# A change to a kernel

A Trainium2 kernel in Tile for eight cores. Each change is traced through the code before it is run; then its result is given, and at the end why.

## The inputs

From the reference program:

~~~python
kernel_name = 'mk_prb_d1_jaxref_r8_33caee'
~~~

The reference program's inputs, by name, type and shape, before any split over the cores:

~~~text
L0_attn_x: bfloat16 [1, 2048, 128]
L0_attn_Wq: bfloat16 [128, 128]
L0_attn_bq: bfloat16 [128]
L0_attn_Wk: bfloat16 [128, 128]
L0_attn_bk: bfloat16 [128]
L0_attn_Wv: bfloat16 [128, 128]
L0_attn_bv: bfloat16 [128]
L0_attn_Wo: bfloat16 [128, 128]
L0_attn_bo: bfloat16 [128]
L0_attn_U: bfloat16 [8, 8]
L0_attn_V: bfloat16 [8, 8]
L0_ffn_Wqkv: bfloat16 [6, 128, 3072]
L0_ffn_q_scale: bfloat16 [6, 64]
L0_ffn_k_scale: bfloat16 [6, 64]
L0_ffn_Wo: bfloat16 [6, 1024, 128]
L0_ffn_ln_g: bfloat16 [6, 128]
L0_ffn_ln_b: bfloat16 [6, 128]
L0_ffn_W1: bfloat16 [6, 128, 682]
L0_ffn_b1: bfloat16 [6, 682]
L0_ffn_W2: bfloat16 [6, 341, 128]
L0_ffn_b2: bfloat16 [6, 128]
~~~

## The kernel

This version passes the check below.

~~~python
import numpy as np
import ml_dtypes
from concourse import mybir
import concourse.bass as bass
F32 = mybir.dt.float32
BF = mybir.dt.bfloat16
I32 = mybir.dt.int32
AF = mybir.ActivationFunctionType
ALU = mybir.AluOpType
AX = mybir.AxisListType
PSUM = bass.MemoryType.PSUM
GRP = [list(range(8))]
NEG = -1.0e30
NL = 6
ORDER0 = "bbbbbsbsbsh" "aaaabbbbaabbhaabbhaa" "BhassaBBshaBsaasBBsAsBAsBAsBsAAsAAsAAsssss"
ORDER = ("bbbbMMbMbMbMh" "aaaaEbbEbbEaaEbbEhaaEbbEhEaaE"
         "BEhaEaBMBEhaMBEaaMBEBMAEBMAEBMAEBMAEAMAEAMAAEM")
FORDER = "ffMfMfMfEfE"
_SH = ("core_a", "core_b", "hbm")
def input_shard_spec():
    return {
        "L0_attn_Wq": (_SH, None),
        "L0_attn_bq": (_SH,),
        "L0_attn_Wk": (_SH, None),
        "L0_attn_bk": (_SH,),
        "L0_attn_Wv": (_SH, None),
    }
class _Pack:
    def __init__(self):
        self.n = 0
        self.parts = []
        self.loc = {}
    def add(self, name, arr):
        arr = np.asarray(arr, np.float32)
        full = np.zeros((128, arr.shape[1]), np.float32)
        full[: arr.shape[0]] = arr
        self.loc[name] = (self.n, arr.shape[1])
        self.parts.append(full)
        self.n += arr.shape[1]
    def array(self):
        return np.concatenate(self.parts, 1)
def _consts():
    b = _Pack()
    p = np.arange(128)
    b.add("ident", np.eye(128))
    q = p % 32
    kk = np.arange(64)
    ok = (kk[None] >= q[:, None]) & (kk[None] <= q[:, None] + 32)
    b.add("maskS", np.where(ok, 0.0, NEG))
    b.add("cmat", np.eye(128) - 1.0 / 128)
    b.add("ones", np.ones((128, 2)) / 128.0)
    b.add("bones", np.stack([p < 64, p >= 64], 1))
    R = np.zeros((8, 128))
    R[p % 8, p] = 1
    b.add("R", R)
    b.add("bmask", (p[:, None] // 8) == (np.arange(128)[None] // 8))
    bm2 = np.zeros((16, 4, 3, 8))
    for g in range(4):
        if g % 2 == 0:
            bm2[g * 4:g * 4 + 8, g] = 1
    b.add("bm2", bm2.reshape(16, -1))
    f = _Pack()
    half = np.arange(0, 64, 2.0)
    inv = 1.0 / 10000.0 ** (half / 64)
    base = (half + 25.6) / 89.6
    base = np.concatenate([base, base])
    inv = np.concatenate([inv, inv])
    sgn = np.where(np.arange(64) < 32, -1.0, 1.0)
    tb = np.zeros((128, 3, 4, 64))
    for t in range(3):
        pos = (p + 128 * t) if t < 2 else (p % 32 - 32)
        ang = pos[:, None] * inv[None]
        sc = base[None] ** (pos[:, None] / 16.0)
        tb[:, t, 0] = np.cos(ang) * sc * 8.0
        tb[:, t, 1] = np.cos(ang) / sc
        tb[:, t, 2] = sgn * np.sin(ang) * sc * 8.0
        tb[:, t, 3] = sgn * np.sin(ang) / sc
    f.add("tb", tb.reshape(128, -1))
    r = p % 32
    nm = np.zeros((128, 4))
    nm[:, 0] = np.where((r >= 17) & (r < 25), -1.0, 0.0)
    nm[:, 1] = np.where((r >= 9) & (r < 17), -1.0, 0.0)
    nm[:, 2] = (r == 0)
    f.add("nm", nm)
    cores = []
    for c in range(8):
        k = _Pack()
        okc = ok.copy()
        if c == 0:
            okc[:32, :32] = False
        k.add("maskS0", np.where(okc, 0.0, NEG))
        sx = np.zeros((128, 8, 128))
        if c > 0:
            sx[:, c - 1] = np.eye(128)
        k.add("selx", sx.reshape(128, -1))
        k.add("flag", np.full((128, 2), float(c > 0)))
        cores.append(k.array())
    return b, f, k.loc, np.stack(cores)
def kernel(tc, ins, outs):
    nc = tc.nc
    V, S, G, T = nc.vector, nc.scalar, nc.gpsimd, nc.tensor
    x = ins["L0_attn_x"][0]
    out = outs[0][0]
    bp, fp, kloc, karr = _consts()
    bt = nc.inline_tensor(bp.array().astype(ml_dtypes.bfloat16), name="cst_b")
    ft = nc.inline_tensor(fp.array().astype(np.float32), name="cst_f")
    idt = nc.inline_tensor(np.eye(128).astype(np.float32), name="cst_i")
    kt = nc.inline_tensor(karr.astype(ml_dtypes.bfloat16), name="cst_k")
    pid = nc.partition_id()
    prv = (pid + 7) % 8
    from contextlib import ExitStack
    with ExitStack() as es:
        es.enter_context(tc.manual_schedule(engines={mybir.EngineType.PE}))
        cp = es.enter_context(tc.tile_pool(name="cst", bufs=1))
        wp = es.enter_context(tc.tile_pool(name="wts", bufs=1))
        sp = es.enter_context(tc.tile_pool(name="work", bufs=2))
        sp1 = es.enter_context(tc.tile_pool(name="work1", bufs=1))
        ap_ = es.enter_context(tc.tile_pool(name="awork", bufs=2))
        pb = es.enter_context(tc.tile_pool(name="psb", bufs=4, space=PSUM))
        pa = es.enter_context(tc.tile_pool(name="psa", bufs=1, space=PSUM))
        def bank(nm):
            return pb.tile([128, 512], F32, name=nm, tag="b")
        def bankb(nm):
            return pb.tile([128, 1024], BF, name=nm, tag="b")
        cb = cp.tile([128, bp.n], BF, name="cb")
        cf = cp.tile([128, fp.n], F32, name="cf")
        ck = cp.tile([128, karr.shape[2]], BF, name="ck")
        xo = cp.tile([128, 2, 128], BF, name="xo")
        xh = cp.tile([64, 128], BF, name="xh")
        xo2 = cp.tile([128, 2, 128], BF, name="xo2")
        idf = cp.tile([128, 128], F32, name="idf")
        nc.sync.dma_start(out=xo[:], in_=x[bass.ds(pid * 256, 256), :].rearrange("(t p) c -> p t c", p=128))
        nc.sync.dma_start(out=xh[:], in_=x[bass.ds(prv * 256 + 192, 64), :])
        nc.scalar.dma_start(out=idf[:], in_=idt[:, :])
        nc.scalar.dma_start(out=cb[:], in_=bt[:, :])
        def C(n, rows=128):
            o, w = bp.loc[n]
            return cb[0:rows, o:o + w]
        def CF(n, rows=128):
            o, w = fp.loc[n]
            return cf[0:rows, o:o + w]
        def CK(n):
            o, w = kloc[n]
            return ck[:, o:o + w]
        ident, identf = C("ident"), idf[:]
        Wqkv = [wp.tile([128, 3072], BF, name=f"wqkv{l}", tag="wqkv", bufs=2) for l in range(NL)]
        Wo = [wp.tile([128, 8, 128], BF, name=f"wo{l}") for l in range(NL)]
        W1 = [wp.tile([128, 682], BF, name=f"w1{l}") for l in range(NL)]
        W2 = [wp.tile([128, 3, 128], BF, name=f"w2{l}") for l in range(NL)]
        cols = wp.tile([128, 12, NL], BF, name="cols")
        sct = wp.tile([128, NL, 2, 64], BF, name="sct")
        ZQ = [wp.tile([128, 2, 512], BF, name=f"ZQ{g}") for g in range(4)]
        zv = wp.tile([128, 16, 2, 128], BF, name="zv")
        G.memset(cols[:], 0.0)
        G.memset(zv[:], 0.0)
        G.memset(zv[:, :, 0, 8:9], 1.0)
        G.memset(zv[:, :, 1, 40:41], 1.0)
        for g in range(4):
            G.memset(ZQ[g][0:64, 1, :], 0.0)
            G.memset(ZQ[g][64:128, 0, :], 0.0)
        SZ = [128, 128, 85]
        def load_w(l):
            if l == 0:
                for c in (0, 1, 2):
                    nc.sync.dma_start(out=Wqkv[l][:, c * 1024:c * 1024 + 1024], in_=ins["L0_ffn_Wqkv"][l, :, c * 1024:c * 1024 + 1024])
            else:
                nc.sync.dma_start(out=Wqkv[l][:], in_=ins["L0_ffn_Wqkv"][l])
        def load_r(l):
            nc.sync.dma_start(out=Wo[l][:], in_=ins["L0_ffn_Wo"][l].rearrange("(c p) o -> p c o", p=128))
            nc.sync.dma_start(out=W1[l][:], in_=ins["L0_ffn_W1"][l])
            nc.sync.dma_start(out=W2[l][:, 0:2, :], in_=ins["L0_ffn_W2"][l, 0:256, :].rearrange("(c p) o -> p c o", p=128))
            nc.sync.dma_start(out=W2[l][0:85, 2, :], in_=ins["L0_ffn_W2"][l, 256:341, :])
        def load_small():
            for j, n in ((0, "q"), (1, "k")):
                src = ins[f"L0_ffn_{n}_scale"][:, :].unsqueeze(0)
                nc.sync.dma_start(out=sct[:, :, j, :], in_=src.to_broadcast([128, NL, 64]))
        def load_cols():
            for i in range(2):
                for c in range(3):
                    o = 341 * i + 128 * c
                    nc.sync.dma_start(out=cols[0:SZ[c], 3 * i + c, :], in_=ins["L0_ffn_b1"][:, o:o + SZ[c]].rearrange("l p -> p l"))
            for i, n in enumerate(("ln_g", "ln_b", "b2")):
                nc.sync.dma_start(out=cols[:, 6 + i, :], in_=ins["L0_ffn_" + n].rearrange("l p -> p l"))
        wq = wp.tile([16, 3, 128], BF, name="wq")
        bqk = wp.tile([16, 2], BF, name="bqk")
        uv = wp.tile([8, 2, 8], BF, name="uv")
        wof = wp.tile([128, 128], BF, name="wof")
        bcol = wp.tile([128, 2], BF, name="bcol")
        def load_a():
            for i, n in enumerate(("Wq", "Wk", "Wv")):
                nc.scalar.dma_start(out=wq[:, i, :], in_=ins["L0_attn_" + n][:, :])
            nc.scalar.dma_start(out=bqk[:, 0:1], in_=ins["L0_attn_bq"][:].unsqueeze(1))
            nc.scalar.dma_start(out=bqk[:, 1:2], in_=ins["L0_attn_bk"][:].unsqueeze(1))
            nc.scalar.dma_start(out=uv[:, 0, :], in_=ins["L0_attn_U"][:, :])
            nc.scalar.dma_start(out=uv[:, 1, :], in_=ins["L0_attn_V"][:, :])
        def load_a2():
            nc.sync.dma_start(out=wof[:], in_=ins["L0_attn_Wo"][:, :])
            nc.sync.dma_start(out=bcol[:, 0:1], in_=ins["L0_attn_bv"][:].unsqueeze(1))
            nc.sync.dma_start(out=bcol[:, 1:2], in_=ins["L0_attn_bo"][:].unsqueeze(1))
        load_w(0)
        nc.sync.dma_start(out=cf[:], in_=ft[:, :])
        nc.sync.dma_start(out=ck[:], in_=kt[bass.ds(pid, 1)].rearrange("o p f -> (o p) f"))
        load_small()
        load_a()
        load_r(0)
        load_w(1)
        load_cols()
        load_a2()
        for l in range(1, NL):
            load_r(l)
        for l in range(2, NL):
            load_w(l)
        nc.sync.dma_start(out=xo2[:], in_=x[bass.ds(pid * 256, 256), :].rearrange("(p t) c -> p t c", t=2))
        def rsqrt(dst, s, np_, n, nm, tg="", E=None):
            E = V
            y = sp.tile([128, n], F32, name=f"rsy{nm}", tag=f"rsy{n}{tg}")
            t = sp.tile([128, n], F32, name=f"rst{nm}", tag=f"rst{n}{tg}")
            E.tensor_scalar(y[0:np_].bitcast(I32), s.bitcast(I32), -0.5, float(0x5F3759DF), op0=ALU.mult, op1=ALU.add)
            if E is G:
                for i in range(2):
                    G.tensor_tensor(t[0:np_], y[0:np_], y[0:np_], op=ALU.mult)
                    G.tensor_tensor(t[0:np_], t[0:np_], s, op=ALU.mult)
                    G.tensor_scalar(t[0:np_], t[0:np_], -0.5, 1.5, op0=ALU.mult, op1=ALU.add)
                    G.tensor_tensor(dst if i == 1 else y[0:np_], t[0:np_], y[0:np_], op=ALU.mult)
                return
            for i in range(2):
                E.scalar_tensor_tensor(t[0:np_], y[0:np_], -0.5, y[0:np_], op0=ALU.mult, op1=ALU.mult)
                E.tensor_tensor(t[0:np_], t[0:np_], s, op=ALU.mult)
                E.scalar_tensor_tensor(dst if i == 1 else y[0:np_], t[0:np_], 1.5, y[0:np_], op0=ALU.add, op1=ALU.mult)
        def ln_tok(src, np_, n, dst, nm):
            mv = sp.tile([128, n, 2], F32, name=f"mv{nm}", tag=f"mv{nm}")
            st = sp.tile([128, n, 6], F32, name=f"st{nm}", tag=f"st{nm}")
            for i in range(n):
                V.bn_stats(st[0:np_, i, :], src[0:np_, i, :])
                V.bn_aggr(mv[0:np_, i, :], st[0:np_, i, :])
            ve = sp.tile([128, n], F32, name=f"ve{nm}", tag=f"ve{nm}")
            rs = sp.tile([128, n], F32, name=f"rr{nm}", tag=f"rr{nm}")
            V.tensor_scalar(ve[0:np_], mv[0:np_, :, 1], 1e-5, None, op0=ALU.add)
            rsqrt(rs[0:np_], ve[0:np_], np_, n, nm, nm, V)
            for i in range(n):
                V.tensor_scalar(dst[0:np_, i, :], src[0:np_, i, :], mv[0:np_, i, 0:1], rs[0:np_, i:i + 1], op0=ALU.subtract, op1=ALU.mult)
        wmt = cp.tile([128, 512], BF, name="wmt")
        V.memset(wmt[:], 1.0)
        def warm(n, after=None):
            with ExitStack() as ws:
                ws.enter_context(tc.high_priority(-3000))
                wb = pa.tile([128, 512], F32, name="wb", tag="ax", bufs=3)
                for _ in range(n):
                    T.matmul(wb[:], wmt[:, 0:128], wmt[:], start=True, stop=True)
        warm(14)
        xno = cp.tile([128, 2, 128], F32, name="xno")
        ln_tok(xo, 128, 2, xno, "o")
        xhv = xh[:].unsqueeze(1)
        xnh = cp.tile([64, 1, 128], F32, name="xnh")
        ln_tok(xhv, 64, 1, xnh, "h")
        xT = sp.tile([128, 256], F32, name="xT0", tag="xT")
        p0 = bank("p0")
        for t in range(2):
            T.transpose(p0[:, t * 128:t * 128 + 128], xno[:, t, :], identf)
        warm(6, T.transpose(p0[:, 256:320], xnh[:, 0, :], idf[0:64, 0:64]).ins)
        V.tensor_copy(xT[:], p0[:, 0:256])
        flag = cp.tile([128, 1], F32, name="flagf")
        V.tensor_copy(flag[:], CK("flag")[:, 0:1])
        hx0 = sp.tile([128, 34], F32, name="hx0")
        V.tensor_scalar(hx0[:, 0:33], p0[:, 256 + 31:256 + 64], flag[:], None, op0=ALU.mult)
        xg = wp.tile([128, 8, 512], BF, name="xg")
        xs_ = cp.tile([128, 512], BF, name="xhl")
        V.tensor_copy(xs_[:, 0:256], p0[:, 0:256])
        V.tensor_tensor(xs_[:, 256:512], p0[:, 0:256], xs_[:, 0:256], op=ALU.subtract)
        with tc.collective(replica_groups=GRP, shared_outs=[xg[:]], sems=1) as cc:
            (recv,) = cc.sems
            cc.remote_dma_broadcast_einops(xg[:], xs_[:], remote_sem=recv, repeat="R p f -> S p R f")
            cc.wait_inc(recv, 16, acquire=[xg[:]])
        colf = cp.tile([128, 12, NL], F32, name="colf")
        b1f = cp.tile([128, 6, NL], F32, name="b1f")
        tabs = []
        for l in range(NL):
            tb = wp.tile([128, 3, 4, 64], BF, name=f"tb{l}")
            E = V if l == 0 else G
            tbc = CF("tb").rearrange("p (t j c) -> p t j c", t=3, j=4)
            E.tensor_tensor(tb[:, :, 0:2, :], tbc[:, :, 0:2, :], sct[:, l].unsqueeze(1).to_broadcast([128, 3, 2, 64]), op=ALU.mult)
            for i in range(2):
                E.tensor_tensor(tb[:, :, 2:4, 32 * i:32 * i + 32], tbc[:, :, 2:4, 32 * i:32 * i + 32],
                                sct[:, l, :, 32 - 32 * i:64 - 32 * i].unsqueeze(1).to_broadcast([128, 3, 2, 32]), op=ALU.mult)
            tabs.append(tb)
        def prep_b1():
            V.tensor_copy(colf[:], cols[:])
            V.tensor_copy(b1f[:], colf[:, 0:6, :])
            b1p = bank("b1p")
            for l in range(NL):
                for i in range(6):
                    off = 341 * (i // 3) + 128 * (i % 3)
                    n = SZ[i % 3]
                    T.matmul(b1p[0:n, l * 6 + i:l * 6 + i + 1], W1[l][:, off:off + n], cols[:, 7, l:l + 1], start=True, stop=True)
            for i in range(6):
                n = SZ[i % 3]
                pv_ = b1p[0:n, 0:36].rearrange("p (l i) -> p l i", l=NL)[:, :, i]
                V.tensor_tensor(b1f[0:n, i, :], pv_, colf[0:n, i, :], op=ALU.add)
        def exchange(mine, n, nm):
            return exchange_b(exchange_a(mine, n, nm), n, nm)
        def exchange_a(mine, n, nm):
            ev = sp.tile([128, 8, n], BF, name=f"ev{nm}", tag=f"ev{n}")
            with tc.collective(replica_groups=GRP, shared_outs=[ev[:]], sems=1) as cc:
                (recv,) = cc.sems
                cc.remote_dma_broadcast_einops(ev[:], mine[:], remote_sem=recv, repeat="R p f -> S p R f")
                cc.wait_inc(recv, 16, acquire=[ev[:]])
            return ev
        def exchange_b(ev, n, nm):
            hx = bank(f"hx{nm}")
            sx = CK("selx").rearrange("p (r c) -> p r c", r=8)
            for r in range(8):
                gate[nm[0]] = T.matmul(hx[:, 0:n], sx[:, r, :], ev[:, r, :], start=(r == 0), stop=(r == 7)).ins
            return hx
        def abank(nm):
            return pa.tile([128, 512], F32, name=nm, tag="ax", bufs=3)
        def amax(nm):
            return pa.tile([128, 512], F32, name=nm, tag="ax", bufs=3)
        wu = sp1.tile([128, 128], BF, name="wu")
        bvf = sp1.tile([128, 2], F32, name="bvf")
        YN = wp.tile([128, 16, 16], BF, name="YN")
        ZK = wp.tile([128, 2048], BF, name="ZK")
        BU = sp1.tile([128, 16, 8], BF, name="BU")
        BV = sp1.tile([128, 16, 8], BF, name="BV")
        def a_setup():
            pr = abank("prep")
            T.matmul(pr[:, 0:16], C("R", 8), uv[:].rearrange("p a b -> p (a b)"), start=True, stop=True)
            rep = sp1.tile([128, 2, 8], BF, name="rep")
            V.tensor_copy(rep[:], pr[:, 0:16].rearrange("p (a b) -> p a b", a=2))
            bm = C("bmask").rearrange("p (h r) -> p h r", h=16)
            V.tensor_tensor(BU[:], bm, rep[:, 0, :].unsqueeze(1).to_broadcast([128, 16, 8]), op=ALU.mult)
            V.tensor_tensor(BV[:], bm, rep[:, 1, :].unsqueeze(1).to_broadcast([128, 16, 8]), op=ALU.mult)
            BV2 = sp1.tile([16, 4, 32], BF, name="BV2")
            V.memset(BV2[:], 0.0)
            V.tensor_tensor(BV2[:, :, 1:25].rearrange("p g (i r) -> p g i r", i=3),
                            C("bm2", 16).rearrange("p (g i r) -> p g i r", g=4, i=3),
                            rep[0:16, 1, :].unsqueeze(1).unsqueeze(1).to_broadcast([16, 4, 3, 8]), op=ALU.mult)
            BV2f = BV2[:].rearrange("p g r -> p (g r)")
            yield
            pr2 = abank("prep2")
            T.matmul(pr2[:, 0:128], wq[:, 0, :], BV2f, start=True, stop=True)
            T.matmul(pr2[:, 128:256], wq[:, 1, :], BV2f, start=True, stop=True)
            T.matmul(pr2[:, 256:272], wq[:, 2, :], BV[0:16, 0:2, :].rearrange("p h r -> p (h r)"), start=True, stop=True)
            T.matmul(pr2[:, 280:281], BV2f, bqk[:, 0:1], start=True, stop=True)
            T.matmul(pr2[:, 281:282], BV2f, bqk[:, 1:2], start=True, stop=True)
            wz = sp1.tile([128, 2, 272], BF, name="wz")
            V.tensor_copy(wz[:, 0, :], pr2[:, 0:272])
            V.tensor_tensor(wz[:, 1, :], pr2[:, 0:272], wz[:, 0, :], op=ALU.subtract)
            zb = sp1.tile([128, 2], F32, name="zb")
            sq8 = float(1.0 / np.sqrt(np.float32(8.0)))
            V.tensor_scalar(zb[:, 0:1], pr2[:, 280:281], sq8, None, op0=ALU.mult)
            V.tensor_tensor(zb[:, 1:2], pr2[:, 281:282], CF("nm")[:, 2:3], op=ALU.add)
            yield
            for g in range(4):
                gs = slice(g * 512, g * 512 + 512)
                xhi_g = xg[:, 2 * g:2 * g + 2, 0:256]
                xlo_g = xg[:, 2 * g:2 * g + 2, 256:512]
                for qk in range(2):
                    pz = abank("pz")[:]
                    wsl = slice(qk * 128, qk * 128 + 128)
                    T.matmul(pz, wz[:, 0, wsl], xhi_g, start=True, stop=False)
                    T.matmul(pz, wz[:, 1, wsl], xhi_g, start=False, stop=False)
                    T.matmul(pz, wz[:, 0, wsl], xlo_g, start=False, stop=True)
                    zf = ap_.tile([128, 512], F32, name=f"zf{qk}{g}", tag="zf", bufs=1)
                    S.activation(zf[:], pz, AF.Identity, bias=zb[:, qk:qk + 1], scale=(sq8 if qk == 0 else 1.0))
                    zh = ap_.tile([128, 512], BF, name=f"zh{qk}{g}", tag="zh", bufs=1)
                    S.activation(zh[:], pz, AF.Identity, bias=zb[:, qk:qk + 1], scale=(sq8 if qk == 0 else 1.0))
                    if qk == 0:
                        for h in range(2):
                            r = slice(64 * h, 64 * h + 64)
                            V.scalar_tensor_tensor(ZQ[g][r, h, :], zh[r, :], CF("nm")[r, qk:qk + 1], zf[r, :], op0=ALU.mult, op1=ALU.add)
                    else:
                        V.scalar_tensor_tensor(ZK[:, gs], zh[:], CF("nm")[:, qk:qk + 1], zf[:], op0=ALU.mult, op1=ALU.add)
                yield
            pvz = abank("pvz")
            for t in range(16):
                T.matmul(pvz[:, t * 16:t * 16 + 16], xg[:, t // 2, (t % 2) * 128:(t % 2) * 128 + 128], wz[:, 0, 256:272], start=True, stop=True)
            for h in range(2):
                V.tensor_copy(zv[:, :, h, 32 * h:32 * h + 8], pvz[:, 0:256].rearrange("p (t h r) -> p t h r", t=16, h=2)[:, :, h])
            yield
        def a_oproj():
            pw1 = abank("pw1")
            pwt = pw1[:].bitcast(BF)
            T.transpose(pwt[:, 0:128], wof[:], ident)
            woT = sp1.tile([128, 128], BF, name="woT")
            V.tensor_copy(woT[:], pwt[:, 0:128])
            yield
            pw2 = abank("pw2")
            T.matmul(pw2[:, 0:128], BU[:].rearrange("p h r -> p (h r)"), woT[:], start=True, stop=True)
            T.matmul(pw2[:, 128:129], BV[:].rearrange("p h r -> p (h r)"), bcol[:, 0:1], start=True, stop=True)
            T.matmul(pw2[:, 129:130], ident, bcol[:, 1:2], start=True, stop=True)
            V.tensor_copy(wu[:], pw2[:, 0:128])
            V.tensor_copy(bvf[:, 0:1], pw2[:, 128:129])
            V.tensor_copy(bvf[:, 1:2], pw2[:, 129:130])
            yield
        nmbs = {}
        def a_pass1(qc):
            mp = ap_.tile([128, 2, 4, 4], F32, name=f"mp{qc}", tag="mp")
            for qt in range(4):
                for kc in range(4):
                    for h in range(2):
                        ps = amax("ps")
                        T.matmul(ps[:], ZQ[qc][:, h, qt * 128:qt * 128 + 128], ZK[:, kc * 512:kc * 512 + 512], start=True, stop=True)
                        V.tensor_reduce(mp[:, h, qt, kc:kc + 1], ps[:], axis=AX.X, op=ALU.max)
                        yield
            nm_ = ap_.tile([128, 2, 4], F32, name=f"nm{qc}", tag="nm")
            V.tensor_reduce(nm_[:], mp[:], axis=AX.X, op=ALU.max, negate=True)
            nmb = ap_.tile([128, 8], BF, name=f"nmb{qc}", tag="nmb")
            V.tensor_copy(nmb[:], nm_[:].rearrange("p h q -> p (h q)"))
            nmbs[qc] = nmb
        def a_pass2(qc):
            nmb = nmbs[qc]
            pm = abank("pm")
            for h in range(2):
                for qt in range(4):
                    T.matmul(pm[64 * h:64 * h + 1, qt * 128:qt * 128 + 128], nmb[:, h * 4 + qt:h * 4 + qt + 1], ident, start=True, stop=True)
            for h in range(2):
                S.copy(ZQ[qc][64 * h:64 * h + 1, h, :], pm[64 * h:64 * h + 1, :])
            yield
            yield
            pv_ = pa.tile([128, 512], F32, name="pv", tag="av", bufs=1)
            prev = []
            def flush():
                kc, h, PA = prev.pop(0)
                T.matmul(pv_[:], zv[:, kc, h, :], PA[:], start=(kc == 0 and h == 0), stop=(kc == 15 and h == 1), skip_group_check=True)
            for kc in range(16):
                for h in range(2):
                    if len(prev) == 2:
                        flush()
                    pe = abank("pe")
                    T.matmul(pe[:], ZK[:, kc * 128:kc * 128 + 128], ZQ[qc][:, h, :], start=True, stop=True)
                    PA = ap_.tile([128, 512], BF, name=f"PA{qc}{kc}{h}", tag="PA", bufs=4)
                    S.activation(PA[:], pe[:], AF.Exp)
                    prev.append((kc, h, PA))
                    yield
            flush()
            yield
            flush()
            ys = ap_.tile([64, 512], F32, name=f"ys{qc}", tag="ys")
            S.copy(ys[:], pv_[0:64, :])
            yield
            pyt = abank("pyt")
            for qt in range(4):
                T.transpose(pyt[:, qt * 64:qt * 64 + 64], ys[:, qt * 128:qt * 128 + 128], idf[0:64, 0:64])
            pv4 = pyt[:, 0:256].rearrange("p (q h r) -> p q h r", q=4, h=2)
            rdy = ap_.tile([128, 4, 2], F32, name=f"rdy{qc}", tag="rdy")
            V.reciprocal(rdy[:], pv4[:, :, :, 8])
            V.tensor_tensor(YN[:, qc * 4:qc * 4 + 4, :].rearrange("p q (h r) -> p q h r", h=2), pv4[:, :, :, 0:8],
                            rdy[:].unsqueeze(3).to_broadcast([128, 4, 2, 8]), op=ALU.mult)
        done = {"s": 0, "M": 0}
        def s_all():
            yield from a_setup()
            done["s"] = 1
        def m_all():
            for qc in range(4):
                yield from a_pass1(qc)
                done["M"] = qc + 1
        def e_all():
            for qc in range(4):
                while done["M"] <= qc:
                    next(gens["M"], None)
                yield from a_pass2(qc)
                if qc == 1:
                    yield from a_oproj()
        gens = {"s": s_all(), "M": m_all(), "E": e_all()}
        epos = [0]
        seg = []
        def pull(kd):
            if not done["s"]:
                kd = "s"
            elif kd == "s":
                kd = "M"
            if kd == "E" and done["M"] <= epos[0] // 36:
                kd = "M"
            if kd == "E":
                epos[0] += 1
            next(gens[kd], None)
        gate = {}
        for l in range(NL):
            if l > 0:
                pay = sp.tile([128, 34], BF, name=f"pay{l}", tag="pay")
                V.tensor_copy(pay[:], xT[:, 222:256])
                eva = exchange_a(pay, 34, f"a{l}")
            xs = sp.tile([128, 288], BF, name=f"xs{l}", tag="xs")
            V.tensor_copy(xs[0:64, 160:288], xT[0:64, 128:256])
            S.copy(xs[64:128, 160:288], xT[64:128, 127:255])
            V.tensor_copy(xs[0:64, 32:160], xT[0:64, 0:128])
            S.copy(xs[64:128, 33:160], xT[64:128, 0:127])
            W = Wqkv[l]
            kT = sp.tile([128, 8, 288], BF, name=f"kT{l}", tag="kT", bufs=1)
            qT = sp.tile([128, 8, 256], BF, name=f"qT{l}", tag="qT", bufs=1)
            xn2 = sp.tile([128, 256], F32, name=f"x2{l}", tag="xT")
            VW = [sp.tile([128, 4, 512], BF, name=f"vw{l}{t}", tag=f"vw{t}") for t in range(2)]
            tb = tabs[l]
            Wv = W[:, 2048:3072].rearrange("p (i e f) -> p i e f", i=4, e=2)
            def vwin(t, w):
                pvw = bank("pvw")
                for par in range(2):
                    T.matmul(pvw[64 * par:64 * par + 64, :], xs[:, t * 128 + 32 * w:t * 128 + 32 * w + 64], Wv[:, :, par, :], start=True, stop=True)
                S.copy(VW[t][:, w, :], pvw[:])
            def halo():
                if l == 0:
                    hx = hx0
                else:
                    hx = exchange_b(eva, 34, f"a{l}")[:, 1:34]
                S.copy(xs[0:64, 0:32], hx[0:64, 1:33])
                S.copy(xs[64:128, 0:33], hx[64:128, 0:33])
                yield
                ph = bank("ph")
                for c in range(8):
                    T.matmul(ph[:, c * 32:c * 32 + 32], W[:, 1024 + c * 128:1024 + c * 128 + 128], xs[:, 0:32], start=True, stop=True)
                sqh = sp.tile([128, 8, 32], BF, name=f"sqh{l}", tag="sqh")
                S.activation(sqh[:], ph[:, 0:256].rearrange("p (c k) -> p c k", c=8), AF.Square)
                yield
                ssh = bank("ssh")
                for c in range(8):
                    g, j = c // 2, c % 2
                    T.matmul(ssh[32 * g:32 * g + 32, 2 * j:2 * j + 2], sqh[:, c, :], C("bones"), start=True, stop=True)
                kvh = bank("kvh")
                for g in range(4):
                    T.matmul(kvh[32 * g:32 * g + 32, 0:256], xs[:, 0:32], W[:, 1024 + g * 256:1024 + g * 256 + 256], start=True, stop=True)
                ssv = sp.tile([128, 4], F32, name=f"ssv{l}", tag="ssv4")
                V.tensor_scalar(ssv[:], ssh[:, 0:4], 1e-24, None, op0=ALU.max)
                rsh = sp.tile([128, 4], F32, name=f"rsh{l}", tag="rsh")
                rsqrt(rsh[:], ssv[:], 128, 4, f"h{l}")
                khn = sp.tile([128, 4, 64], BF, name=f"khn{l}", tag="khn")
                V.tensor_tensor(khn[:], kvh[:, 0:256].rearrange("p (h c) -> p h c", h=4), rsh[:].unsqueeze(2).to_broadcast([128, 4, 64]), op=ALU.mult)
                yield
                vwin(0, 0)
                khc = sp.tile([128, 4, 64], BF, name=f"khc{l}", tag="khc")
                khs = sp.tile([128, 4, 64], BF, name=f"khs{l}", tag="khs")
                V.tensor_tensor(khc[:], khn[:], tb[:, 2, 1, :].unsqueeze(1).to_broadcast([128, 4, 64]), op=ALU.mult)
                for i in range(2):
                    V.tensor_tensor(khs[:, :, 32 * i:32 * i + 32], khn[:, :, 32 - 32 * i:64 - 32 * i],
                                    tb[:, 2, 3, 32 * i:32 * i + 32].unsqueeze(1).to_broadcast([128, 4, 32]), op=ALU.mult)
                yield
                kth = bank("kth")
                for j in range(2):
                    T.matmul(kth[:, j * 128:j * 128 + 128], khc[:, 2 * j:2 * j + 2, :], ident, start=True, stop=False)
                    T.matmul(kth[:, j * 128:j * 128 + 128], khs[:, 2 * j:2 * j + 2, :], ident, start=False, stop=True)
                S.copy(kT[:, :, 0:32].rearrange("p (g j) k -> p j g k", j=2), kth[:, 0:256].rearrange("p (j g k) -> p j g k", j=2, g=4))
            def qk(t):
                xt = xs[:, 32 + t * 128:160 + t * 128]
                sq = sp.tile([128, 16, 128], BF, name=f"sq{l}{t}", tag="sq")
                for b4 in range(4):
                    pr = bank("pr")
                    for i in range(4):
                        c = b4 * 4 + i
                        gate["pr"] = T.matmul(pr[:, i * 128:i * 128 + 128], W[:, c * 128:c * 128 + 128], xt, start=True, stop=True).ins
                    S.activation(sq[:, b4 * 4:b4 * 4 + 4, :], pr[:].rearrange("p (c k) -> p c k", c=4), AF.Square)
                    yield
                ss = bank("ss")
                for c in range(16):
                    gate["ss"] = T.matmul(ss[:, 2 * c:2 * c + 2], sq[:, c, :], C("bones"), start=True, stop=True).ins
                ssv = sp.tile([128, 32], F32, name=f"sv{l}{t}", tag="ssv32")
                V.tensor_scalar(ssv[:], ss[:, 0:32], 1e-24, None, op0=ALU.max)
                rs = sp.tile([128, 32], F32, name=f"rs{l}{t}", tag="rs32")
                rsqrt(rs[:], ssv[:], 128, 32, f"{l}{t}")
                yield
                vwin(t, 3)
                vwin(t, 2)
                yield
                if t == 1:
                    vwin(t, 1)
                    vwin(t, 0)
                    yield
                qn = sp.tile([128, 32, 64], BF, name=f"qn{l}{t}", tag="qn")
                qc = sp.tile([128, 32, 64], BF, name=f"qc{l}{t}", tag="qc")
                qs = sp.tile([128, 32, 64], BF, name=f"qs{l}{t}", tag="qs")
                def rope(j):
                    hs = slice(16 * j, 16 * j + 16)
                    for b4 in (2 * j, 2 * j + 1):
                        pq = bank("pq")
                        T.matmul(pq[:], xt, W[:, b4 * 512:b4 * 512 + 512], start=True, stop=True)
                        V.tensor_tensor(qn[:, b4 * 8:b4 * 8 + 8, :], pq[:].rearrange("p (h c) -> p h c", h=8),
                                        rs[:, b4 * 8:b4 * 8 + 8].unsqueeze(2).to_broadcast([128, 8, 64]), op=ALU.mult)
                        if b4 % 2 == 0:
                            yield
                    V.tensor_tensor(qc[:, hs, :], qn[:, hs, :], tb[:, t, j, :].unsqueeze(1).to_broadcast([128, 16, 64]), op=ALU.mult)
                    for i in range(2):
                        V.tensor_tensor(qs[:, hs, 32 * i:32 * i + 32], qn[:, hs, 32 - 32 * i:64 - 32 * i],
                                        tb[:, t, 2 + j, 32 * i:32 * i + 32].unsqueeze(1).to_broadcast([128, 16, 32]), op=ALU.mult)
                    yield
                def flip(j):
                    for b4 in (2 * j, 2 * j + 1):
                        pt = bank("pt")
                        for i in range(4):
                            c = b4 * 4 + i
                            T.matmul(pt[:, i * 128:i * 128 + 128], qc[:, 2 * c:2 * c + 2, :], ident, start=True, stop=False)
                            T.matmul(pt[:, i * 128:i * 128 + 128], qs[:, 2 * c:2 * c + 2, :], ident, start=False, stop=True)
                        src = pt[:].rearrange("p (c k) -> p c k", c=4)
                        if b4 < 2:
                            S.copy(qT[:, b4 * 4:b4 * 4 + 4, t * 128:t * 128 + 128], src)
                        else:
                            S.copy(kT[:, b4 * 4 - 8:b4 * 4 - 4, 32 + t * 128:160 + t * 128], src)
                        yield
                if t == 1:
                    yield from rope(0)
                    yield from rope(1)
                    yield from flip(0)
                    yield from flip(1)
                else:
                    yield from rope(1)
                    yield from flip(1)
                    vwin(0, 1)
                    yield
                    yield from rope(0)
                    yield from flip(0)
            OT = sp.tile([128, 8, 256], BF, name=f"OT{l}", tag="OT", bufs=1)
            def att(t):
                Sp = [bank("S0"), bank("S1")]
                mS = CK("maskS0") if t == 0 else C("maskS")
                for par in range(2):
                    T.matmul(Sp[par][:], ident, mS.unsqueeze(1).to_broadcast([128, 8, 64]), start=True, stop=False, skip_group_check=True)
                for j in range(8):
                    for w in range(4):
                        for par in range(2):
                            r = slice(par * 64, par * 64 + 64)
                            a0 = t * 128 + 32 * w
                            gate["s"] = T.matmul(Sp[par][32 * w:32 * w + 32, j * 64:j * 64 + 64], qT[r, j, a0:a0 + 32], kT[r, j, a0:a0 + 64],
                                     start=False, stop=False, skip_group_check=True).ins
                ng = sp.tile([128, 2, 8], BF, name=f"ng{l}{t}", tag="ng")
                for par in range(2):
                    V.tensor_reduce(ng[:, par, :], Sp[par][:].rearrange("p (j k) -> p j k", j=8), axis=AX.X, op=ALU.max, negate=True)
                yield
                P = sp.tile([128, 2, 8, 64], BF, name=f"P{l}{t}", tag="P")
                PT = sp.tile([128, 2, 4, 128], BF, name=f"PT{l}{t}", tag="PT")
                for par in range(2):
                    T.matmul(Sp[par][:], ident, ng[:, par, :].unsqueeze(2).to_broadcast([128, 8, 64]), start=False, stop=True, skip_group_check=True)
                    S.activation(P[:, par], Sp[par][:].rearrange("p (j k) -> p j k", j=8), AF.Exp)
                    yield
                pp = bankb("pp")
                for par in range(2):
                    for i in range(4):
                        T.transpose(pp[:, par * 512 + i * 128:par * 512 + i * 128 + 128], P[:, par, 2 * i:2 * i + 2, :].rearrange("p e k -> p (e k)"), ident)
                    src = pp[:, par * 512:par * 512 + 512].rearrange("p (i q) -> p i q", i=4)
                    if par == 0:
                        V.tensor_copy(PT[:, par], src)
                    else:
                        S.copy(PT[:, par], src)
                    yield
                On = sp.tile([128, 16, 64], BF, name=f"On{l}{t}", tag="On")
                rD = sp.tile([128, 16], F32, name=f"rD{l}{t}", tag="rD")
                pd = bank("pd")
                pdv = pd[:, 0:16].rearrange("p (i e a) -> p i e a", i=4, e=2)
                for par in range(2):
                    for i in range(4):
                        T.matmul(pdv[:, i, :, par], PT[:, par, i, :], C("bones"), start=True, stop=True)
                V.reciprocal(rD[:], pd[:, 0:16])
                po = [bank("po0"), bank("po1")]
                for par in range(2):
                    for i in range(4):
                        for w in range(4):
                            for e in range(2):
                                r = slice(e * 64, e * 64 + 64)
                                T.matmul(po[e][w * 32:w * 32 + 32, (2 * i + par) * 64:(2 * i + par) * 64 + 64], PT[r, par, i, w * 32:w * 32 + 32],
                                         VW[t][r, w, (2 * i + par) * 64:(2 * i + par) * 64 + 64], start=True, stop=True)
                yield
                pot = bankb("pot")
                OTv = OT[:].rearrange("p (i e) q -> p e i q", e=2)
                for e in range(2):
                    V.tensor_tensor(On[:].rearrange("p (i e a) c -> p e i a c", e=2, a=2)[:, e], po[e][:].rearrange("p (i a c) -> p i a c", i=4, a=2),
                                    rD[:].rearrange("p (i e a) -> p e i a", e=2, a=2)[:, e].unsqueeze(3).to_broadcast([128, 4, 2, 64]), op=ALU.mult)
                    for i in range(4):
                        h = 4 * i + 2 * e
                        T.transpose(pot[:, e * 512 + i * 128:e * 512 + i * 128 + 128], On[:, h:h + 2, :].rearrange("p a c -> p (a c)"), ident)
                    S.copy(OTv[:, e, :, t * 128:t * 128 + 128], pot[:, e * 512:e * 512 + 512].rearrange("p (i q) -> p i q", i=4))
                    yield
                py = bank("py")
                for ci, c in enumerate((0, 2, 4, 6, 1, 3, 5, 7)):
                    T.matmul(py[:, 0:128], Wo[l][:, c, :], OT[:, c, t * 128:t * 128 + 128], start=(ci == 0), stop=(ci == 7))
                gate["v"] = V.tensor_tensor(xn2[:, t * 128:t * 128 + 128], py[:, 0:128], xT[:, t * 128:t * 128 + 128], op=ALU.add).ins
                yield
            def run(order, g):
                for ch in order:
                    if ch in "EMs":
                        pull(ch)
                    else:
                        next(g[ch], None)
            run(ORDER0 if l == 0 else ORDER, dict(a=qk(0), b=qk(1), h=halo(), A=att(0), B=att(1)))
            if l == 0:
                prep_b1()
            xT = xn2
            xn3 = sp.tile([128, 256], F32, name=f"x3{l}", tag="xT")
            def ffn():
                pay2 = sp.tile([128, 2], BF, name=f"payb{l}", tag="payb")
                V.tensor_copy(pay2[:], xT[:, 254:256])
                evb = exchange_a(pay2, 2, f"b{l}")
                xf = sp.tile([128, 256], BF, name=f"xf{l}", tag="xf")
                V.tensor_copy(xf[0:64, :], xT[0:64, :])
                V.tensor_copy(xf[64:128, 1:256], xT[64:128, 0:255])
                yield
                hx2 = exchange_b(evb, 2, f"b{l}")
                V.tensor_copy(xf[64:128, 0:1], hx2[64:128, 1:2])
                pdd = bank("pdd")
                warm(3, T.matmul(pdd[:, 0:256], C("cmat"), xf[:], start=True, stop=True).ins)
                dq = sp.tile([128, 256], BF, name=f"dq{l}", tag="dq")
                S.activation(dq[:], pdd[:, 0:256], AF.Square)
                ds = sp.tile([128, 256], BF, name=f"ds{l}", tag="ds")
                S.copy(ds[:], pdd[:, 0:256])
                yield
                pvr = bank("pvr")
                for t in range(2):
                    wi = T.matmul(pvr[:, t:t + 1], dq[:, t * 128:t * 128 + 128], C("ones")[:, 0:1], start=True, stop=True).ins
                warm(6, wi)
                vv = sp.tile([128, 2], F32, name=f"vv{l}", tag="vv")
                V.tensor_scalar(vv[:], pvr[:, 0:2], 1e-5, None, op0=ALU.add)
                rr = sp.tile([128, 2], F32, name=f"rrf{l}", tag="rrf")
                rsqrt(rr[:], vv[:], 128, 2, f"f{l}")
                yield
                prb = bank("prb")
                for t in range(2):
                    mi = T.matmul(prb[:, t * 128:t * 128 + 128], rr[:, t:t + 1].to_broadcast([128, 128]), identf, start=True, stop=True).ins
                warm(2, mi)
                xnf = sp.tile([128, 256], BF, name=f"xnf{l}", tag="xnf")
                V.scalar_tensor_tensor(xnf[:], ds[:], colf[:, 6, l:l + 1], prb[:, 0:256], op0=ALU.mult, op1=ALU.mult)
                yield
                us = []
                pz = []
                for i in range(3):
                    n = SZ[i]
                    pz_ = bank("pz")
                    T.matmul(pz_[0:n, 0:256], W1[l][:, 341 + 128 * i:341 + 128 * i + n], xnf[:], start=True, stop=True)
                    wi = T.matmul(pz_[0:n, 256:512], W1[l][:, 128 * i:128 * i + n], xnf[:], start=True, stop=True).ins
                    ge = sp.tile([128, 256], BF, name=f"ge{l}{i}", tag=f"ge{i}")
                    S.activation(ge[0:n, :], pz_[0:n, 0:256], AF.Gelu, bias=b1f[0:n, 3 + i, l:l + 1])
                    u = sp.tile([128, 256], BF, name=f"u{l}{i}", tag=f"u{i}")
                    V.scalar_tensor_tensor(u[0:n, :], pz_[0:n, 256:512], b1f[0:n, i, l:l + 1], ge[0:n, :], op0=ALU.add, op1=ALU.mult)
                    us.append(u)
                yield
                warm(3, wi)
                dm = sp.tile([1, 2], F32, name=f"dm{l}", tag="dm")
                S.activation(dm[:, 0:1], ge[0:1, 0:1], AF.Exp, scale=0.0)
                pw = bank("pw")
                for i in range(3):
                    n = SZ[i]
                    mi = T.matmul(pw[:, 0:256], W2[l][0:n, i, :], us[i][0:n, :], start=(i == 0), stop=(i == 2))
                if l < NL - 1:
                    warm(5, mi.ins)
                V.scalar_tensor_tensor(xn3[:], pw[:, 0:256], colf[:, 8, l:l + 1], xT[:], op0=ALU.add, op1=ALU.add)
                yield
            gf = ffn()
            run(FORDER, dict(f=gf))
            for _ in gf:
                pass
            xT = xn3
        fin = sp1.tile([128, 256], F32, name="fin")
        V.tensor_scalar(fin[:], xT[:], bvf[:, 1:2], None, op0=ALU.add)
        pt2 = bank("pt2")
        for t in range(2):
            T.transpose(pt2[:, t * 128:t * 128 + 128], fin[:].rearrange("c (p t) -> c t p", t=2)[:, t], identf)
        base = sp1.tile([128, 256], F32, name="base")
        V.tensor_tensor(base[:], pt2[:, 0:256], xo2[:].rearrange("p t c -> p (t c)"), op=ALU.add)
        for _ in gens["M"]:
            pass
        for _ in gens["E"]:
            pass
        YR = wp.tile([128, 8, 32], BF, name="YR")
        from concourse.kernels.custom_comms.mesh import tile_mesh_alltoall_device
        tile_mesh_alltoall_device(tc, YR[:], YN[:].rearrange("p (s t) c -> p s (t c)", s=8), replica_groups=GRP)
        yT = sp1.tile([128, 256], BF, name="yT")
        for t in range(2):
            yc = sp1.tile([128, 8, 16], BF, name=f"yc{t}")
            V.tensor_copy(yc[:], YR[:, :, t * 16:t * 16 + 16])
            pyb = bankb("pyb")
            T.transpose(pyb[:, 0:128], yc[:].rearrange("p r c -> p (r c)"), ident)
            S.activation(yT[:, t * 128:t * 128 + 128], pyb[:, 0:128], AF.Identity, bias=bvf[:, 0:1])
        pf = bank("pf")
        for t in range(2):
            T.matmul(pf[:, t * 128:t * 128 + 128], yT[:].rearrange("c (p t) -> c t p", t=2)[:, t], wu[:], start=True, stop=True)
        fo = sp1.tile([128, 256], BF, name="fo")
        V.tensor_tensor(fo[:], pf[:, 0:256], base[:], op=ALU.add)
        ev = sp1.tile([128, 8, 256], BF, name="evf")
        with tc.collective(replica_groups=GRP, shared_outs=[ev[:]], sems=1) as cc:
            (recv,) = cc.sems
            cc.remote_dma_broadcast_einops(ev[:], fo[:], remote_sem=recv, repeat="R p f -> S p R f")
            cc.wait_inc(recv, 16, acquire=[ev[:]])
        nc.sync.dma_start(out=out[:, :].rearrange("(r p t) c -> p r (t c)", r=8, t=2), in_=ev[:])
~~~

## The check

Each version is built for the chip and then run in the instruction-level simulator with its race detector on. The run must end, and the outputs must be finite and agree with the reference within bounds. A version can fail by a data race, a semaphore race, a deadlock, NaN or inf, wrong values, a read of memory that it has not written, or a refusal by the build. The simulator fills memory that was never written with NaN and refuses most reads of bytes that still belong to an earlier tile. Tile gives a tile its slot at its first write; tiles of one tag take their slots in the order in which the code first writes them, while other ready work may be reordered; a deadlock over slots is found when the kernel is built.

## Change 1, to the kernel above

~~~diff
--- before.py
+++ after.py
@@ -12,10 +12,10 @@
 GRP = [list(range(8))]
 NEG = -1.0e30
 NL = 6
-ORDER0 = "bbbbbsbsbsh" "aaaabbbbaabbhaabbhaa" "BhassaBBshaBsaasBBsAsBAsBAsBsAAsAAsAAsssss"
-ORDER = ("bbbbMMbMbMbMh" "aaaaEbbEbbEaaEbbEhaaEbbEhEaaE"
-         "BEhaEaBMBEhaMBEaaMBEBMAEBMAEBMAEBMAEAMAEAMAAEM")
-FORDER = "ffMfMfMfEfE"
+ORDER0 = "bbbbsbvvsh" "bbaabbaaabbvaavbbvaa" "BhsBaBaBhBsvBaaBshBsvABsvAAsAAsvAMAMAMA"
+ORDER = ("bbbbMMMbvvh" "bbaabbaaEabbvEaavbbEvaaE"
+         "BhEBaMBaBhEBvMBaaEBhhMBEvMABpEvAAMEAAMEAMEAMAEA")
+FORDER = "ffMff"
 _SH = ("core_a", "core_b", "hbm")
 def input_shard_spec():
     return {
@@ -497,6 +497,10 @@
                 for par in range(2):
                     T.matmul(pvw[64 * par:64 * par + 64, :], xs[:, t * 128 + 32 * w:t * 128 + 32 * w + 64], Wv[:, :, par, :], start=True, stop=True)
                 S.copy(VW[t][:, w, :], pvw[:])
+            def vals():
+                for t, w in ((1, 3), (1, 2), (1, 1), (1, 0), (0, 3), (0, 2), (0, 1), (0, 0)):
+                    vwin(t, w)
+                    yield
             def halo():
                 if l == 0:
                     hx = hx0
@@ -525,7 +529,6 @@
                 khn = sp.tile([128, 4, 64], BF, name=f"khn{l}", tag="khn")
                 V.tensor_tensor(khn[:], kvh[:, 0:256].rearrange("p (h c) -> p h c", h=4), rsh[:].unsqueeze(2).to_broadcast([128, 4, 64]), op=ALU.mult)
                 yield
-                vwin(0, 0)
                 khc = sp.tile([128, 4, 64], BF, name=f"khc{l}", tag="khc")
                 khs = sp.tile([128, 4, 64], BF, name=f"khs{l}", tag="khs")
                 V.tensor_tensor(khc[:], khn[:], tb[:, 2, 1, :].unsqueeze(1).to_broadcast([128, 4, 64]), op=ALU.mult)
@@ -556,13 +559,6 @@
                 rs = sp.tile([128, 32], F32, name=f"rs{l}{t}", tag="rs32")
                 rsqrt(rs[:], ssv[:], 128, 32, f"{l}{t}")
                 yield
-                vwin(t, 3)
-                vwin(t, 2)
-                yield
-                if t == 1:
-                    vwin(t, 1)
-                    vwin(t, 0)
-                    yield
                 qn = sp.tile([128, 32, 64], BF, name=f"qn{l}{t}", tag="qn")
                 qc = sp.tile([128, 32, 64], BF, name=f"qc{l}{t}", tag="qc")
                 qs = sp.tile([128, 32, 64], BF, name=f"qs{l}{t}", tag="qs")
@@ -601,8 +597,6 @@
                 else:
                     yield from rope(1)
                     yield from flip(1)
-                    vwin(0, 1)
-                    yield
                     yield from rope(0)
                     yield from flip(0)
             OT = sp.tile([128, 8, 256], BF, name=f"OT{l}", tag="OT", bufs=1)
@@ -633,10 +627,7 @@
                     for i in range(4):
                         T.transpose(pp[:, par * 512 + i * 128:par * 512 + i * 128 + 128], P[:, par, 2 * i:2 * i + 2, :].rearrange("p e k -> p (e k)"), ident)
                     src = pp[:, par * 512:par * 512 + 512].rearrange("p (i q) -> p i q", i=4)
-                    if par == 0:
-                        V.tensor_copy(PT[:, par], src)
-                    else:
-                        S.copy(PT[:, par], src)
+                    S.copy(PT[:, par], src)
                     yield
                 On = sp.tile([128, 16, 64], BF, name=f"On{l}{t}", tag="On")
                 rD = sp.tile([128, 16], F32, name=f"rD{l}{t}", tag="rD")
@@ -676,23 +667,20 @@
                         pull(ch)
                     else:
                         next(g[ch], None)
-            run(ORDER0 if l == 0 else ORDER, dict(a=qk(0), b=qk(1), h=halo(), A=att(0), B=att(1)))
-            if l == 0:
-                prep_b1()
-            xT = xn2
             xn3 = sp.tile([128, 256], F32, name=f"x3{l}", tag="xT")
             def ffn():
                 pay2 = sp.tile([128, 2], BF, name=f"payb{l}", tag="payb")
-                V.tensor_copy(pay2[:], xT[:, 254:256])
+                V.tensor_copy(pay2[:], xn2[:, 254:256])
                 evb = exchange_a(pay2, 2, f"b{l}")
+                yield
                 xf = sp.tile([128, 256], BF, name=f"xf{l}", tag="xf")
-                V.tensor_copy(xf[0:64, :], xT[0:64, :])
-                V.tensor_copy(xf[64:128, 1:256], xT[64:128, 0:255])
+                V.tensor_copy(xf[0:64, :], xn2[0:64, :])
+                V.tensor_copy(xf[64:128, 1:256], xn2[64:128, 0:255])
                 yield
                 hx2 = exchange_b(evb, 2, f"b{l}")
                 V.tensor_copy(xf[64:128, 0:1], hx2[64:128, 1:2])
                 pdd = bank("pdd")
-                warm(3, T.matmul(pdd[:, 0:256], C("cmat"), xf[:], start=True, stop=True).ins)
+                warm(1, T.matmul(pdd[:, 0:256], C("cmat"), xf[:], start=True, stop=True).ins)
                 dq = sp.tile([128, 256], BF, name=f"dq{l}", tag="dq")
                 S.activation(dq[:], pdd[:, 0:256], AF.Square)
                 ds = sp.tile([128, 256], BF, name=f"ds{l}", tag="ds")
@@ -701,7 +689,7 @@
                 pvr = bank("pvr")
                 for t in range(2):
                     wi = T.matmul(pvr[:, t:t + 1], dq[:, t * 128:t * 128 + 128], C("ones")[:, 0:1], start=True, stop=True).ins
-                warm(6, wi)
+                warm(5, wi)
                 vv = sp.tile([128, 2], F32, name=f"vv{l}", tag="vv")
                 V.tensor_scalar(vv[:], pvr[:, 0:2], 1e-5, None, op0=ALU.add)
                 rr = sp.tile([128, 2], F32, name=f"rrf{l}", tag="rrf")
@@ -710,7 +698,7 @@
                 prb = bank("prb")
                 for t in range(2):
                     mi = T.matmul(prb[:, t * 128:t * 128 + 128], rr[:, t:t + 1].to_broadcast([128, 128]), identf, start=True, stop=True).ins
-                warm(2, mi)
+                warm(1, mi)
                 xnf = sp.tile([128, 256], BF, name=f"xnf{l}", tag="xnf")
                 V.scalar_tensor_tensor(xnf[:], ds[:], colf[:, 6, l:l + 1], prb[:, 0:256], op0=ALU.mult, op1=ALU.mult)
                 yield
@@ -727,7 +715,7 @@
                     V.scalar_tensor_tensor(u[0:n, :], pz_[0:n, 256:512], b1f[0:n, i, l:l + 1], ge[0:n, :], op0=ALU.add, op1=ALU.mult)
                     us.append(u)
                 yield
-                warm(3, wi)
+                warm(2, wi)
                 dm = sp.tile([1, 2], F32, name=f"dm{l}", tag="dm")
                 S.activation(dm[:, 0:1], ge[0:1, 0:1], AF.Exp, scale=0.0)
                 pw = bank("pw")
@@ -735,11 +723,14 @@
                     n = SZ[i]
                     mi = T.matmul(pw[:, 0:256], W2[l][0:n, i, :], us[i][0:n, :], start=(i == 0), stop=(i == 2))
                 if l < NL - 1:
-                    warm(5, mi.ins)
-                V.scalar_tensor_tensor(xn3[:], pw[:, 0:256], colf[:, 8, l:l + 1], xT[:], op0=ALU.add, op1=ALU.add)
+                    warm(3, mi.ins)
+                V.scalar_tensor_tensor(xn3[:], pw[:, 0:256], colf[:, 8, l:l + 1], xn2[:], op0=ALU.add, op1=ALU.add)
                 yield
             gf = ffn()
-            run(FORDER, dict(f=gf))
+            run(ORDER0 if l == 0 else ORDER, dict(a=qk(0), b=qk(1), h=halo(), v=vals(), A=att(0), B=att(1), p=gf))
+            if l == 0:
+                prep_b1()
+            run(FORDER, dict(p=gf, f=gf))
             for _ in gf:
                 pass
             xT = xn3
~~~

### Trace

1. Hunks in order.
 - ORDER0, ORDER and FORDER are rewritten, with new letters `v` and `p`.
 - `vals()` is added. It yields after each of eight `vwin(t, w)` calls, which touch `VW[t]` and tag `b` banks.
 - `vwin(0, 0)` leaves `halo()`.
 - The `vwin` calls and their yields leave `qk(t)`, including `vwin(0, 1)` for t = 0.
 - The `PT` copy for par 0 moves from Vector to Scalar (PSUM `pp` to SBUF `PT`).
 - `ffn()` is defined before the run, reads `xn2` instead of `xT`, and gains a yield after `exchange_a`.
 - The warm counts shrink (bank tag `ax`).
 - `gf` enters the main run as `p`, and FORDER maps both `p` and `f` to it.

2. For every letter but `E`, `M` and `s`, `run` only calls `next(g[ch], None)`, so the order strings alone decide how far `run` takes each of those generators. Nexts needed to finish each one:
 - `qk(0)`: 4 for the `pr` blocks, 1 for `ss`, then rope(1) 2, flip(1) 2, rope(0) 2, flip(0) 2. That is 13.
 - `qk(1)`: 5 + 2 + 2 + 2 + 2 = 13.
 - `vals`: 8.
 - `att`: scores 1, exp 2, transposes 2, `po` 1, `OT` 2, `py` 1. That is 9.
 - `ffn`: 7, the last one holding the `xn3` write.
 - `halo`: yields follow the `xs` copies, `sqh`, `khn` and `khs`. The code from `kth = bank("kth")` comes after the fourth yield, so it needs a fifth next.

3. ORDER (layers 1 to 5).
 - b: 5 in the first part and 8 in the second, 13. a: 9 in the second and 4 in the third, 13.
 - v: 2 + 3 + 3 = 8. B: 9. A: 9.
 - h: 1 in the first part, none in the second, and "Bh", "BaBh", "Bhh" in the third, which is 4. The total is 5, so `kth` and its copy run.
 - p: 1, placed after the ninth B.

4. ORDER0 (layer 0).
 - First part `bbbbbsbvvsh`: b 6, v 2, h 1.
 - Second part `bbaabbaaabbvaavbbvaa`: b 8, a 9, v 3, h 0.
 - Third part, spelled out: B h s B a B a B h B s v B a a B s h B s v A B s v A A s A A s v A M A M A M A. That gives B 9, A 9, a 4, v 4 and h 3.
 - Totals are b 14, a 13, v 9, A 9, B 9 and h 4. The extra b and v are harmless, because `next(..., None)` swallows them.
 - s reaches 9, and `a_setup` needs 8 to set `done["s"]`.

5. Does anything else drive layer 0's halo to its fifth step? After the main run come `prep_b1()`, then `run(FORDER, dict(p=gf, f=gf))` with `ffMff`, then `for _ in gf`. None names `h`, and the generator is local to the iteration. The old ORDER0 held five h: one, two and two. So in layer 0 the lines `kth = bank("kth")` and `S.copy(kT[:, :, 0:32]...` are never emitted.

6. Who else writes `kT[:, :, 0:32]` in layer 0? `flip` writes `kT[:, ..., 32 + t * 128:160 + t * 128]`, so columns 32:160 and 160:288. No memset touches `kT`. The tile has tag `kT` with `bufs=1`, and layer 0's is the first of that tag, so no earlier layer filled the columns.

7. Who reads them? `att(0)` with w = 0 has a0 = 0 and reads `kT[r, j, a0:a0 + 64]`, columns 0:64, for j = 0 to 7 and both parities. Its first step is the first A of ORDER0, so these sixteen matmuls are emitted on every core. Windows w = 1 to 3 start at column 32 and stay clear; `att(1)` starts at 128. The mask cannot save it: on core 0 `maskS0` adds NEG to the accumulation, but a NaN operand still gives a NaN sum. The `hx0` flag scales only `xs`.

8. Remaining reads in emission order.
 - B1 in layer 0 reads `kT` from column 128. Columns 128:160 come from flip(1) of `qk(0)`, which is a steps 8 and 9. Exactly nine a steps precede B1, so it is covered.
 - `qk(0)` reads `xs[64:128, 32]`, written by h step 1, which precedes the first a.
 - `vwin(0, 0)` reads `xs[:, 0:64]`, also after h step 1. B6 needs `VW[1]`, from v steps 1 to 4, and A6 needs `VW[0]`, from v steps 5 to 8. Both precede.

9. Does `ffn` read `xn2` too early? In ORDER, `p` follows B9, whose add writes `xn2[:, 128:256]`, and the first `ffn` step reads only 254:256. The `xf` read of all columns comes in FORDER, after A9. Tag `xT` has two slots; `xn3` takes its slot at its write, after the last reads of the old `xT` in B9 and A9. In layer 0 the whole of `ffn` follows the run.

10. Could slots of tag `b` (four) deadlock first?
 - In layer 0, S0 and S1 live from B1 to B3 with one extra bank (`ph`, `pq`) between.
 - `pp` is open from B4 to B5 while h3 takes `ssh` and `kvh`, three in all.
 - After B6, po0 and po1 stay while `pvw` or `pt` pass; `pot` at B7 joins them.
 - In ORDER, after B7, `pot` and po1 stay and `kth` finds a slot. A1's S0 and S1 plus B9's `py` make three.
 No cycle appears.

11. The `PT` copy on Scalar reads PSUM and writes SBUF. The Trainium skill's PSUM page allows ScalarE to read any dtype there, so this is legal. Fewer warm matmuls remove no producer, since nothing reads `wb`.

12. Weighing. The one fault met is certain on every schedule: layer 0's `att(0)` consumes 32 key columns that nothing wrote, because ORDER0 gives `halo` four steps and it needs five. The simulator's NaN would otherwise spread through `Sp` into the output, but the cause met first is the read of unwritten SBUF. NaN on the way is the alternative label. The forecast is failure by a read of never-written memory.

Verdict before the run: it reads memory that it has not written, or goes out of bounds (chance of passing: 3 in 100).

### Result

The version read memory that it had not written, or went out of bounds.

~~~text
concourse.bass_interp.WorkerFailure: Worker process crashed during simulation: 1 (exit code 1), 2 (exit code 1), 3 (exit code 1), 4 (exit code 1), 5 (exit code 1), 6 (exit code 1), 7 (exit code 1), 8 (exit code 1)
Worker 1 raised RuntimeError: Attempt to read data for sbuf tensor kT0_358 (id: 84) accessed memory that's partially uninitialized
(The other workers' errors are in this exception's `raised`, and on stderr.)
~~~

## Trying a fix

Step 5 found it: `kT0_358` is layer 0's `kT`, whose columns 0:32 need a fifth h. The same slip hides in ORDER: 5 × 13 = 65 E pulls at most, but `a_oproj` writes `bvf` on the 74th, while `fin` reads it before `gens["E"]` is drained.

~~~diff
--- before.py
+++ after.py
@@ -13,5 +13,5 @@
 NEG = -1.0e30
 NL = 6
-ORDER0 = "bbbbsbvvsh" "bbaabbaaabbvaavbbvaa" "BhsBaBaBhBsvBaaBshBsvABsvAAsAAsvAMAMAMA"
+ORDER0 = "bbbbsbvvsh" "bbaabbaaabbvaavbbvaa" "BhsBaBaBhBsvBaaBshhBsvABsvAAsAAsvAMAMAMA"
 ORDER = ("bbbbMMMbvvh" "bbaabbaaEabbvEaavbbEvaaE"
          "BhEBaMBaBhEBvMBaaEBhhMBEvMABpEvAAMEAAMEAMEAMAEA")
@@ -735,4 +735,8 @@
                 pass
             xT = xn3
+        for _ in gens["M"]:
+            pass
+        for _ in gens["E"]:
+            pass
         fin = sp1.tile([128, 256], F32, name="fin")
         V.tensor_scalar(fin[:], xT[:], bvf[:, 1:2], None, op0=ALU.add)
@@ -742,8 +746,4 @@
         base = sp1.tile([128, 256], F32, name="base")
         V.tensor_tensor(base[:], pt2[:, 0:256], xo2[:].rearrange("p t c -> p (t c)"), op=ALU.add)
-        for _ in gens["M"]:
-            pass
-        for _ in gens["E"]:
-            pass
         YR = wp.tile([128, 8, 32], BF, name="YR")
         from concourse.kernels.custom_comms.mesh import tile_mesh_alltoall_device
~~~

The fifth h comes before the first A, as in ORDER, so `kT` is whole. `kth` joins `pot` and `po1`: three of four banks of tag `b`. Draining both generators before `fin` puts the `bvf` writes first. About 50 E pulls are spent by then, so `nmb` 0 and 1 have been read and two slots suffice. The remaining risk is a later fault in the reordered `ffn` or exchanges that the first one hid. Chance of passing: 80 in 100.

The patched version passed the check.

The run confirms the two repairs together, on the simulator only; neither was tested alone, and no run showed the `bvf` fault. The fifth `h` cures the missing copy, and draining before `fin` supplies a write that the code places too late. That move gives up emitting the transposes and `base` ahead of the attention tail, so on the tensor engine they now follow it. The forecast's "About 50 E pulls" recounts to 51.

## Why change 1 failed

The deciding rule comes from the code: a generator emits only as far as `next` takes it, and nothing drains `halo()` after the run. Before the change, the fifth `h` protected `kT`, and the larger number of `E` in `ORDER` and `FORDER` brought `a_oproj` ahead of `fin`. A chip would be harmed too: by the code, layer 0's first window would score against whatever bytes SBUF held, as keys (not run).

The trace in hindsight. The forecast was right, by the right cause. Steps 2, 5, 6 and 7 decided it, with step 4's count of h. Recounted, the failing ORDER0's totals are b 13, a 13, v 9, s 9, A 9, B 9, h 4.

Step 4 is false about b: it miscounts the first string, which the diff gives as `bbbbsbvvsh`, with five b and not six. The total is 13, exactly what `qk(1)` needs, so of b and v only v has an extra letter; the count of h is unaffected.

Step 12's "The one fault met" is incomplete. The steps count neither E nor the pulls that `a_oproj` needs, so they pass over `bvf`: E is pulled 51 times in the layers, after `pull` turns the other 14 of its 65 letters into M. Step 10's "No cycle appears" followed a partial walk of tag `b`, and its `pvw` passing while po0 and po1 stay is false: neither string has a `v` between the sixth and the eighth B or A. The patched version shows no build deadlock with its own order; the failing order's slots rest on that version's having reached simulation. The `PT` copy and the earlier `ffn` reads, unchanged in the patched version, are settled for the simulator only.

To carry over. When order strings drive generators through `next(..., None)`, count each letter against the yields plus the code after the last yield, for every string separately and for generators that span several layers, and check that the tail's writes are emitted before their readers.
